# A change to a kernel

A Trainium2 kernel in Tile for eight cores. Each change is traced through the code before it is run; then its result is given, and at the end why.

## The inputs

From the reference program:

~~~python
kernel_name = 'mk_seq_postln_d1_jaxref_r8_c66989'
~~~

The reference program's inputs, by name, type and shape, before any split over the cores:

~~~text
L0_attn_x: bfloat16 [2, 1024, 128]
L0_attn_qkv_w: bfloat16 [384, 128]
L0_attn_qkv_b: bfloat16 [384]
L0_attn_out_w: bfloat16 [128, 128]
L0_attn_out_b: bfloat16 [128]
L0_ffn_ln1_weight: bfloat16 [128]
L0_ffn_ln1_bias: bfloat16 [128]
L0_ffn_ln2_weight: bfloat16 [128]
L0_ffn_ln2_bias: bfloat16 [128]
L0_ffn_qkv_weight: bfloat16 [256, 128]
L0_ffn_proj_weight: bfloat16 [128, 128]
L0_ffn_router_weight: bfloat16 [128, 8]
L0_ffn_moe_w1: bfloat16 [8, 128, 512]
L0_ffn_moe_w2: bfloat16 [8, 512, 128]
~~~

## The kernel

This version passes the check below.

~~~python
import numpy as np
import ml_dtypes
import concourse.bass as bass
import concourse.tile as tile
from concourse import mybir
from concourse.kernels.custom_comms.mesh import tile_mesh_allgather_device
F32 = mybir.dt.float32
BF16 = mybir.dt.bfloat16
ACTF = mybir.ActivationFunctionType
OP = mybir.AluOpType
AX = mybir.AxisListType
GROUPS = [list(range(8))]
EPS = 1e-5
CAP = 640.0
TINY = 2.0 ** -100
FAR = 2.0 ** -114
def input_shard_spec():
    return {}
def _slots(c):
    pair = (c & 4) | ((c & 2) ^ 2)
    quad = (c & 4) ^ 4
    return [c, c ^ 1, pair, pair + 1, quad, quad + 1, quad + 2, quad + 3]
def _tables():
    bf = ml_dtypes.bfloat16
    slopes = 0.5 ** np.arange(16, dtype=np.float64)
    idx = np.arange(128)
    eye = np.eye(128)
    upper = (idx[:, None] < idx[None, :]).astype(np.float64)
    center = eye - 1.0 / 128.0
    head = ((idx[:, None] // 8) == np.arange(16)[None, :]).astype(np.float64)
    first = np.concatenate([eye, head], axis=1).astype(bf)
    sq = np.concatenate([upper, np.ones((128, 128)), center], axis=1).astype(bf)
    dec = np.exp(-slopes[None, :, None] * np.abs(idx[:, None, None] - idx[None, None, :]))
    dec = dec.reshape(128, 2048).astype(bf)
    fq = np.stack([np.exp(-slopes[None, :] * (128 - idx[:, None])), np.exp(-slopes[None, :] * idx[:, None]), np.ones((128, 16))], axis=2)
    slope = np.broadcast_to(-slopes[None, :], (128, 16))
    key = np.broadcast_to(idx[None, :], (128, 128))
    stat = np.concatenate([fq.reshape(128, 48), slope, key], axis=1).astype(np.float32)
    per = np.zeros((8, 128, 224 + 16), np.float32)
    for c in range(8):
        f = np.zeros((128, 7, 16, 2))
        for t, j in enumerate(_slots(c)[1:]):
            if j > c:
                f[:, t, :, 0] = np.exp(-slopes[None, :] * (128 * (j - c - 1) + idx[:, None]))
            else:
                f[:, t, :, 1] = np.exp(-slopes[None, :] * (128 * (c - j) - idx[:, None]))
        per[c, :, :224] = f.reshape(128, 224)
        per[c, :, 224:232] = (np.arange(8) < c).astype(np.float32)
        per[c, :, 232:240] = 128 * (c - np.array(_slots(c)))[None, :] + idx[:, None]
    return first, sq, dec, stat, per
def kernel(tc, ins, outs):
    nc = tc.nc
    out = outs[0]
    ins = {k: v[:] for k, v in ins.items()}
    x = ins["L0_attn_x"]
    first_np, sq_np, dec_np, stat_np, per_np = _tables()
    first_d = nc.inline_tensor(first_np, name="tab_first")
    sq_d = nc.inline_tensor(sq_np, name="tab_sq")
    dec_d = nc.inline_tensor(dec_np, name="tab_dec")
    stat_d = nc.inline_tensor(stat_np, name="tab_stat")
    per_d = nc.inline_tensor(per_np, name="tab_per")
    pid = nc.sync.partition_id()
    PE, ACT, DVE, POOL = (mybir.EngineType.PE, mybir.EngineType.Activation, mybir.EngineType.DVE, mybir.EngineType.Pool)
    with (
        nc.allow_non_contiguous_dma("small vectors"),
        nc.allow_low_precision("bf16 matmul operands"),
        tc.sbuf_pool(name="const", bufs=1) as cp,
        tc.sbuf_pool(name="work", bufs=2) as wp,
        tc.sbuf_pool(name="probs", bufs=8) as pp,
        tc.psum_pool(name="ps_s", bufs=2) as ps_s,
        tc.psum_pool(name="ps_a", bufs=2) as ps_a,
        tc.psum_pool(name="ps_m", bufs=2) as ps_m,
    ):
        consts = {}
        def ct(shape, dt, name):
            if name not in consts:
                consts[name] = cp.tile(shape, dt, name=name)
            return consts[name]
        again = []
        def wt(shape, dt, name):
            return wp.tile(shape, dt, name=name, tag=name)
        def mt(shape, dt, name):
            if again:
                return ps_s.tile(shape, dt, name=name, tag="s")
            return ps_m.tile(shape, dt, name=name, tag="m")
        first = ct([128, 144], BF16, "first")
        nc.scalar.dma_start(out=first[:], in_=first_d[:])
        ident, head = first[:, 0:128], first[:, 128:144]
        qw_n = ct([128, 3, 128], BF16, "qw_n")
        nc.scalar.dma_start(out=qw_n[:], in_=ins["L0_attn_qkv_w"].rearrange("(a p) d -> p a d", p=128))
        qbr = ct([1, 16, 3, 8], BF16, "qbr")
        nc.scalar.dma_start(out=qbr[:].rearrange("p h e d -> p (h e d)"), in_=ins["L0_attn_qkv_b"].unsqueeze(0))
        sq = ct([128, 384], BF16, "sq")
        nc.scalar.dma_start(out=sq[:], in_=sq_d[:])
        upper, ones, center = (sq[:, i * 128:(i + 1) * 128] for i in range(3))
        c2 = (pid & 4) + 2 - (pid & 2)
        c4 = 4 - (pid & 4)
        c1 = (pid & 6) + 1 - (pid & 1)
        xo_n = [ct([128, 128], BF16, f"xo_n{b}") for b in range(2)]
        nc.sync.dma_start(out=xo_n[0][:], in_=x[0, bass.ds(pid * 128, 128), :])
        xn1 = ct([128, 2, 128], BF16, "xn1")
        nc.sync.dma_start(out=xn1[:], in_=x[:, bass.ds(c1 * 128, 128), :].rearrange("b p d -> p b d"))
        xn2 = [ct([128, 2, 128], BF16, f"xn2{b}") for b in range(2)]
        xn4 = [ct([128, 4, 128], BF16, f"xn4{b}") for b in range(2)]
        per = ct([128, 240], F32, "per")
        dec = ct([128, 2, 1024], BF16, "dec")
        for b in range(2):
            nc.sync.dma_start(out=xn2[b][:], in_=x[b, bass.ds(c2 * 128, 256), :].rearrange("(n p) d -> p n d", p=128))
            if b == 0:
                nc.sync.dma_start(out=per[:], in_=per_d[bass.ds(pid, 1)].rearrange("o p f -> (o p) f"))
                nc.sync.dma_start(out=dec[:].rearrange("p a f -> p (a f)"), in_=dec_d[:])
            nc.sync.dma_start(out=xn4[b][:], in_=x[b, bass.ds(c4 * 128, 512), :].rearrange("(n p) d -> p n d", p=128))
            if b == 0:
                nc.sync.dma_start(out=xo_n[1][:], in_=x[1, bass.ds(pid * 128, 128), :])
        stat = ct([128, 192], F32, "stat")
        nc.sync.dma_start(out=stat[:], in_=stat_d[:])
        rows = ct([4, 128], BF16, "rows")
        for r, nm in enumerate(["L0_ffn_ln1_weight", "L0_ffn_ln1_bias", "L0_ffn_ln2_weight", "L0_ffn_ln2_bias"]):
            nc.sync.dma_start(out=rows[r:r + 1, :], in_=ins[nm].unsqueeze(0))
        orow = ct([1, 128], BF16, "orow")
        nc.sync.dma_start(out=orow[:], in_=ins["L0_attn_out_b"].unsqueeze(0))
        ow_n = ct([128, 128], BF16, "ow_n")
        nc.sync.dma_start(out=ow_n[:], in_=ins["L0_attn_out_w"])
        w2_n = ct([128, 2, 128], BF16, "w2_n")
        nc.sync.dma_start(out=w2_n[:], in_=ins["L0_ffn_qkv_weight"].rearrange("(a p) d -> p a d", p=128))
        pw_n = ct([128, 128], BF16, "pw_n")
        nc.sync.dma_start(out=pw_n[:], in_=ins["L0_ffn_proj_weight"])
        rw_b = ct([128, 8], BF16, "rw_b")
        nc.sync.dma_start(out=rw_b[:], in_=ins["L0_ffn_router_weight"])
        m1 = ct([128, 8, 512], BF16, "m1")
        nc.sync.dma_start(out=m1[:], in_=ins["L0_ffn_moe_w1"].rearrange("e d f -> d e f"))
        m2 = ct([128, 8, 4, 128], BF16, "m2")
        nc.sync.dma_start(out=m2[:], in_=ins["L0_ffn_moe_w2"].rearrange("e (c p) d -> p e c d", p=128))
        fq = stat[:, 0:48].rearrange("p (h s) -> p h s", s=3)
        slope, keypos = stat[:, 48:64], stat[:, 64:192]
        qpos = per[:, 232:240]
        ftab = per[:, 0:224].rearrange("p (t h s) -> p t h s", t=7, h=16)
        before = per[:, 224:232]
        xTo = [ct([128, 128], BF16, f"xTo{b}") for b in range(2)]
        xTg = [{1: ct([128, 1, 128], BF16, f"xTa{b}"), 2: ct([128, 2, 128], BF16, f"xTb{b}"), 4: ct([128, 4, 128], BF16, f"xTc{b}")} for b in range(2)]
        kTg = [{0: ct([128, 1, 128], BF16, f"kTo{b}"), 1: ct([128, 1, 128], BF16, f"kTa{b}"), 2: ct([128, 2, 128], BF16, f"kTb{b}"), 4: ct([128, 4, 128], BF16, f"kTc{b}")} for b in range(2)]
        qx = [[ct([128, 8, 128], BF16, f"qx{b}{g}") for g in range(2)] for b in range(2)]
        v0 = [ct([128, 16, 9], BF16, f"v0{b}") for b in range(2)]
        vv = [[ct([128, 16, 19], BF16, f"vv{b}_{t}") for t in range(1, 8)] for b in range(2)]
        vr = [[v[:, :, 1:19].rearrange("p h (s d) -> p h s d", s=2) for v in vb] for vb in vv]
        flags = ct([128, 2, 17], BF16, "flags")
        wT = ct([128, 3, 16, 8], BF16, "wT")
        wqT, wkT, wvT = (wT[:, i].rearrange("p h d -> p (h d)") for i in range(3))
        hm = ct([128, 16, 128], BF16, "hm")
        mhalf = ct([128, 1], F32, "mhalf")
        one_sq = ct([128, 128], BF16, "one_sq")
        qbp = ct([128, 3, 16, 8], BF16, "qbp")
        btm = ct([128, 128], BF16, "btm")
        fin = [ct([128, 128], BF16, f"fin{b}") for b in range(2)]
        gat = [ct([128, 8, 128], BF16, f"gat{b}") for b in range(2)]
        idf = ct([128, 128], F32, "idf")
        cenf = ct([128, 128], F32, "cenf")
        qs_ = {}
        L = {}
        acc, oo = {}, {}
        SCALE = float(1 / np.sqrt(8.0))
        def xt_of(b, k):
            return xTo[b][:].unsqueeze(1) if k == 0 else xTg[b][k][:]
        def copy(eng, dst, src):
            if eng is nc.scalar:
                nc.scalar.activation(dst, src, ACTF.Identity)
            else:
                eng.tensor_copy(dst, src)
        def load_x(b, k, eng):
            n = max(k, 1)
            src = {0: xo_n[b][:].unsqueeze(1), 1: xn1[:, b:b + 1, :], 2: xn2[b][:], 4: xn4[b][:]}[k]
            p1 = mt([128, n, 128], BF16, "ps_xt")
            for i in range(n):
                nc.tensor.transpose(p1[:, i, :], src[:, i, :], ident)
            copy(eng, xt_of(b, k), p1[:])
        def make_k(b, k, eng):
            n = max(k, 1)
            p2 = mt([128, n, 128], F32, "ps_k")
            nc.tensor.matmul(p2[:].rearrange("p n j -> p (n j)"), wkT, xt_of(b, k).rearrange("p n j -> p (n j)"), start=True, stop=True)
            copy(eng, kTg[b][k][:], p2[:])
        def make_q(b, eng):
            p3 = mt([128, 128], F32, "ps_q")
            nc.tensor.matmul(p3[:], wqT, xTo[b][:], start=True, stop=False)
            nc.tensor.matmul(p3[:], qbp[:, 0].rearrange("p h d -> p (h d)"), one_sq[:], start=False, stop=True)
            qs = qs_[b] = ct([128, 128], BF16, f"qs{b}")
            if eng is nc.scalar:
                nc.scalar.activation(qs[:], p3[:], ACTF.Identity, scale=SCALE)
            else:
                nc.vector.tensor_scalar(qs[:], p3[:], SCALE, None, op0=OP.mult)
        def make_qx(b, g, lo=0, hi=8):
            nc.vector.tensor_tensor(qx[b][g][:, lo:hi], qs_[b][:].unsqueeze(1).broadcast_to([128, hi - lo, 128]), hm[:, 8 * g + lo:8 * g + hi], op=OP.mult)
        def make_v(b, ts, eng):
            p4 = mt([128, len(ts), 16, 8], F32, "ps_v")
            for i, t in enumerate(ts):
                k = 0 if t == 0 else 1 if t == 1 else 2 if t < 4 else 4
                nc.tensor.matmul(p4[:, i].rearrange("p h d -> p (h d)"), xt_of(b, k)[:, t - k, :], wvT, start=True, stop=True)
            if eng is nc.gpsimd:
                vf = wt([128, 2, 16, 8], F32, "vf")
                nc.vector.tensor_copy(vf[:, 0:len(ts)], p4[:])
                p4 = vf
            for i, t in enumerate(ts):
                if t == 0:
                    nc.vector.tensor_copy(v0[b][:, :, 0:8], p4[:, i])
                else:
                    eng.tensor_tensor(
                        vr[b][t - 1][:, :, :, 0:8],
                        p4[:, i].unsqueeze(2).broadcast_to([128, 16, 2, 8]),
                        ftab[:, t - 1].unsqueeze(3).broadcast_to([128, 16, 2, 8]),
                        op=OP.mult)
        def kblock(b, t):
            k = 0 if t == 0 else 1 if t == 1 else 2 if t < 4 else 4
            return kTg[b][k][:, t - k, :]
        chunks = [(0, t, g) for t in range(8) for g in range(2)] + [(1, t, g) for g in range(2) for t in range(8)]
        prob, raw = {}, {}
        def score(i):
            b, t, g = chunks[i]
            sp = ps_s.tile([128, 2, 512], F32, name="sp", tag="s")
            for j in range(2):
                nc.tensor.matmul(sp[:, j, :], kblock(b, t), qx[b][g][:, 4 * j:4 * j + 4, :].rearrange("p s n -> p (s n)"), start=True, stop=True)
            pr = prob[i] = pp.tile([128, 8, 128], BF16, name="pr", tag="pr")
            nc.scalar.activation(pr[:].rearrange("p h n -> p (h n)"), sp[:].rearrange("p r n -> p (r n)"), ACTF.Exp, bias=-25.0)
        def decay(i):
            b, t, g = chunks[i]
            pd = wt([128, 8, 128], BF16, "pd")
            nc.vector.tensor_mul(pd[:].rearrange("p h n -> p (h n)"), prob[i][:].rearrange("p h n -> p (h n)"), dec[:, g, :])
            raw[i], prob[i] = prob[i], pd
        def apply_v(i):
            b, t, g = chunks[i]
            pr = prob.pop(i)
            key = (b, g if b else 0)
            fresh = key not in acc
            if fresh:
                acc[key] = ps_a.tile([128, 16 if b == 0 else 8, 28], F32, name=f"acc{b}{key[1]}", tag="a")
            out_a, off = acc[key], 8 * key[1]
            for hh in range(8):
                h = 8 * g + hh
                if t == 0:
                    nc.tensor.matmul(out_a[:, h - off, 19:28], pr[:, hh, :], v0[b][:, h, :], start=(fresh and hh == 0), stop=False, skip_group_check=True)
                    if h == 0:
                        nc.tensor.matmul(out_a[:, 0, 0:1], raw[i][:, 0, :], one_sq[:, 0:1], start=False, stop=False, skip_group_check=True)
                else:
                    nc.tensor.matmul(out_a[:, h - off, 0:19], pr[:, hh, :], vv[b][t - 1][:, h], start=(fresh and hh == 0), stop=(t == 7), skip_group_check=True)
        def finish_attn(b, h0, n):
            a = acc[b, h0 // 8][:, 0:n]
            if b not in oo:
                oo[b] = ct([128, 16, 8], BF16, f"o{b}")
            k = 2 if n == 16 else 3
            t1 = wt([128, n, k, 9], F32, f"t1_{n}")
            nc.vector.tensor_tensor(t1[:], a[:, :, 1:1 + 9 * k].rearrange("p h (s d) -> p h s d", s=k),
                                    fq[:, h0:h0 + n, 0:k].unsqueeze(3).broadcast_to([128, n, k, 9]), op=OP.mult)
            t2 = wt([128, n, 9], F32, f"t2_{n}")
            if n == 16:
                nc.vector.tensor_add(t2[:], t1[:, :, 0, :], a[:, :, 19:28])
                nc.vector.tensor_add(t2[:], t2[:], t1[:, :, 1, :])
            else:
                nc.vector.tensor_reduce(t2[:], t1[:].rearrange("p h s d -> p h d s"), axis=AX.X, op=OP.add)
            rc = wt([128, n, 1], F32, f"rc_{n}")
            nc.vector.reciprocal(rc[:], t2[:, :, 8:9])
            nc.vector.tensor_tensor(oo[b][:, h0:h0 + n, :], t2[:, :, 0:8], rc[:].broadcast_to([128, n, 8]), op=OP.mult)
            low = wt([128, n, 1], F32, f"low_{n}")
            def check():
                nc.vector.tensor_scalar(low[:], a[:, :, 0:1], FAR, TINY, op0=OP.mult, op1=OP.add)
                nc.vector.tensor_tensor(flags[:, b, h0:h0 + n].unsqueeze(2), low[:], t2[:, :, 8:9], op=OP.is_le)
                if h0 + n == 16:
                    nil = wt([128, 128], BF16, "nil")
                    nc.vector.tensor_scalar(nil[:], oo[b][:].rearrange("p h d -> p (h d)"), 0.0, 1.0, op0=OP.mult, op1=OP.add, accum_out=flags[:, b, 16:17])
            return check
        def exact_attention():
            xs = ct([128, 2, 8, 128], BF16, "ex_x")
            ks = ct([128, 2, 8, 128], BF16, "ex_k")
            qs = ct([128, 2, 16, 128], BF16, "ex_q")
            os = ct([128, 2, 16, 8], BF16, "ex_o")
            vs = ct([128, 8, 128], BF16, "ex_v")
            dist = ct([128, 8, 128], F32, "ex_dist")
            nc.vector.tensor_tensor(dist[:], keypos.unsqueeze(1).broadcast_to([128, 8, 128]), qpos.unsqueeze(2).broadcast_to([128, 8, 128]), op=OP.subtract)
            nc.vector.scalar_tensor_tensor(dist[:], dist[:], -1.0, dist[:], op0=OP.mult, op1=OP.max)
            for b in range(2):
                for k in (0, 1, 2, 4):
                    nc.gpsimd.tensor_copy(xs[:, b, k:k + max(k, 1), :], xt_of(b, k))
                    nc.gpsimd.tensor_copy(ks[:, b, k:k + max(k, 1), :], kTg[b][k][:])
                for g in range(2):
                    nc.gpsimd.tensor_copy(qs[:, b, 8 * g:8 * g + 8, :], qx[b][g][:])
            sc = ct([128, 1024], F32, "ex_s")
            pr = ct([128, 8, 128], BF16, "ex_p")
            prT = ct([128, 8, 128], BF16, "ex_pT")
            mx, sm, rc = (ct([128, 1], F32, f"ex_{n}") for n in ("mx", "sm", "rc"))
            with tc.For_i(0, 2, 1) as b:
                with tc.For_i(0, 8, 1) as t:
                    pv = ps_s.tile([128, 128], F32, name="ex_pv", tag="s")
                    nc.tensor.matmul(pv[:], xs[:, bass.ds(b, 1), bass.ds(t, 1), :].rearrange("p a o j -> p (a o j)"), wvT, start=True, stop=True)
                    nc.vector.tensor_copy(vs[:, bass.ds(t, 1), :].rearrange("p o d -> p (o d)"), pv[:])
                with tc.For_i(0, 16, 1) as h:
                    sp = ps_s.tile([128, 2, 512], F32, name="ex_sp", tag="s")
                    for j in range(2):
                        nc.tensor.matmul(sp[:, j, :], qs[:, bass.ds(b, 1), bass.ds(h, 1), :].rearrange("p a o n -> p (a o n)"), ks[:, bass.ds(b, 1), 4 * j:4 * j + 4, :].rearrange("p a t n -> p (a t n)"), start=True, stop=True)
                    nc.vector.scalar_tensor_tensor(sc[:], dist[:].rearrange("p t j -> p (t j)"), slope[:, bass.ds(h, 1)], sp[:].rearrange("p a f -> p (a f)"), op0=OP.mult, op1=OP.add)
                    nc.vector.tensor_reduce(mx[:], sc[:], axis=AX.X, op=OP.max)
                    nc.vector.tensor_scalar(mx[:], mx[:], -1.0, None, op0=OP.mult)
                    nc.scalar.activation(pr[:].rearrange("p t j -> p (t j)"), sc[:], ACTF.Exp, bias=mx[:], accum_out=sm[:])
                    pT = ps_s.tile([128, 8, 128], BF16, name="ex_pt", tag="s")
                    for t in range(8):
                        nc.tensor.transpose(pT[:, t, :], pr[:, t, :], ident)
                    nc.vector.tensor_copy(prT[:], pT[:])
                    po = ps_s.tile([128, 8], F32, name="ex_po", tag="s")
                    for t in range(8):
                        nc.tensor.matmul(po[:], prT[:, t, :], vs[:, t, bass.ds(8 * h, 8)], start=(t == 0), stop=(t == 7))
                    nc.vector.reciprocal(rc[:], sm[:])
                    nc.vector.tensor_scalar(os[:, bass.ds(b, 1), bass.ds(h, 1), :].rearrange("p a o d -> p (a o d)"), po[:], rc[:], None, op0=OP.mult)
            for b in range(2):
                nc.vector.tensor_copy(oo[b][:], os[:, b])
        sound = ct([1, 1], mybir.dt.int32, "sound")
        verdict = []
        def count_flags():
            pf = mt([128, 34], F32, "ps_flags")
            nc.tensor.matmul(pf[:], ones, flags[:].rearrange("p b f -> p (b f)"), start=True, stop=True)
            same = wt([1, 34], F32, "same")
            nc.vector.tensor_scalar(same[:], pf[0:1, :], 128.0, 1.0, op0=OP.is_equal, op1=OP.min, accum_out=sound[:])
        def load_flags():
            verdict.append(nc.values_load(sound[:], min_val=0, max_val=1))
        def guard():
            with tc.If(verdict[0] == 0):
                again.append(True)
                exact_attention()
                chain = post_attn(0)
                next(chain)
                pre_y(0)
                for _ in chain:
                    pass
                gate_tanh(0)
                for e2 in range(3):
                    gemm1(0, e2)
                pre_y(1)
                chain = post_attn(1)
                for _ in range(3):
                    next(chain)
                again.clear()
        def late1():
            psr = mt([128, 8], BF16, "ps_rows")
            nc.tensor.transpose(psr[:, 0:4], rows[:], ident[0:4, 0:4])
            cols = ct([128, 4], F32, "cols")
            nc.vector.tensor_copy(cols[:], psr[:, 0:4])
            L["l1w"], L["l1b"], L["l2w"], L["l2b"] = (cols[:, i:i + 1] for i in range(4))
            bb = L["bb"] = ct([128, 128], BF16, "bb")
            nc.gpsimd.tensor_copy(bb[:], L["l1b"].broadcast_to([128, 128]))
            rwf = L["rwf"] = ct([128, 8], F32, "rwf")
            nc.gpsimd.tensor_copy(rwf[:], rw_b[:])
            lbb = L["lbb"] = ct([128, 128], F32, "lbb")
            nc.gpsimd.tensor_copy(lbb[:], L["l2b"].broadcast_to([128, 128]))
        def dummy(n):
            w = ps_s.tile([128, 512], F32, name="wps", tag="s")
            nc.tensor.matmul(w[:, 0:n], warm[:, 0:128], warm[:, 0:n], start=True, stop=True)
        def late_bv():
            bvp = mt([128, 1], F32, "ps_bv")
            nc.tensor.matmul(bvp[:], qbp[:, 2].rearrange("p h d -> p (h d)"), one_sq[:, 0:1], start=True, stop=True)
            bvb = L["bvb"] = ct([128, 1], BF16, "bvb")
            nc.vector.tensor_copy(bvb[:], bvp[:])
        def late2():
            p = mt([128, 4, 128], BF16, "ps_lw")
            for i, w in enumerate([ow_n[:], pw_n[:], w2_n[:, 0, :], w2_n[:, 1, :]]):
                nc.tensor.transpose(p[:, i, :], w, ident)
            lw = L["lw"] = ct([128, 4, 128], BF16, "lw")
            nc.vector.tensor_copy(lw[:], p[:])
            L["woT"] = lw[:, 0, :]
        def scale_weights():
            w2T = L["w2T"] = L["lw"][:, 2:4, :].rearrange("p a c -> p (a c)")
            wp = L["wpT"] = ct([128, 128], BF16, "wpTh")
            nc.gpsimd.tensor_scalar(wp[:], L["lw"][:, 1, :], 0.5, None, op0=OP.mult)
            w2s = L["w2s"] = ct([128, 256], BF16, "w2s")
            nc.vector.tensor_scalar(w2s[:], w2T, L["l1w"], None, op0=OP.mult)
            rws = L["rws"] = ct([128, 8], F32, "rws")
            nc.vector.tensor_scalar(rws[:], rw_b[:], L["l2w"], None, op0=OP.mult)
        def late3():
            bb, w2T, w2s = L["bb"], L["w2T"], L["w2s"]
            pb = mt([128, 256], F32, "ps_b")
            nc.tensor.matmul(pb[:], bb[:], w2T, start=True, stop=True)
            b2 = L["b2"] = ct([128, 8, 4, 8], F32, "b2")
            nc.vector.tensor_copy(b2[:].rearrange("p g e d -> p (g e d)"), pb[:])
            pc = mt([128, 256], F32, "ps_c")
            nc.tensor.matmul(pc[:], center, w2s[:], start=True, stop=True)
            w2c = L["w2c"] = ct([128, 256], BF16, "w2c")
            nc.vector.tensor_copy(w2c[:], pc[:])
        def late4():
            pt = mt([1, 128], F32, "ps_t")
            nc.tensor.matmul(pt[:], L["bvb"][:], L["woT"], start=True, stop=True)
            nc.vector.tensor_tensor(btm[0:1, :], pt[:], orow[:], op=OP.add)
        def late5():
            rwf, rws, lbb = L["rwf"], L["rws"], L["lbb"]
            pr = mt([128, 2, 8], F32, "ps_rw")
            nc.tensor.matmul(pr[:, 0, :], cenf[:], rws[:], start=True, stop=True)
            nc.tensor.matmul(pr[:, 1, :], lbb[:], rwf[:], start=True, stop=True)
            rwc = ct([128, 2, 8], F32, "rwc")
            nc.vector.tensor_copy(rwc[:], pr[:])
            L["rwc"], L["lb"] = rwc[:, 0, :], rwc[:, 1, :]
        def var_of(src, name):
            st = wt([128, 6], F32, "st")
            nc.vector.bn_stats(st[:], src)
            mv = ct([128, 2], F32, "mv" + name)
            return st, mv
        def rsqrt(mv, name, a, c):
            ve = wt([128, 1], F32, "ve" + name)
            nc.vector.tensor_scalar(ve[:], mv[:, 1:2], a, c, op0=OP.mult, op1=OP.add)
            rs = ct([128, 1], F32, "rs" + name)
            nc.gpsimd.tensor_tensor(rs[:], ve[:], mhalf[:], op=OP.pow)
            return rs
        S_ = {0: {}, 1: {}}
        def pre_y(b):
            pyy = S_[1]["py"] if again and b == 1 else mt([128, 2, 128], F32, "ps_y")
            xo = xTo[b][:]
            nc.tensor.matmul(pyy[:, 0, :], xo, ident, start=True, stop=False, skip_group_check=True)
            nc.tensor.matmul(pyy[:, 0, :], one_sq[:], btm[:], start=False, stop=False, skip_group_check=True)
            nc.tensor.matmul(pyy[:, 1, :], ident, xo, start=False, stop=False, skip_group_check=True)
            nc.tensor.matmul(pyy[:, 1, :], btm[:], one_sq[:], start=False, stop=False, skip_group_check=True)
            S_[b]["py"] = pyy
        def post_attn(b):
            S = S_[b]
            late_act = nc.scalar if b == 1 else nc.vector
            p = mt([128, 128], BF16, "ps_oT")
            nc.tensor.transpose(p[:], oo[b][:].rearrange("p h d -> p (h d)"), ident)
            oT = wt([128, 128], BF16, "oT")
            nc.vector.tensor_copy(oT[:], p[:])
            yield
            pyy = S["py"]
            nc.tensor.matmul(pyy[:, 0, :], oT[:], L["woT"], start=False, stop=False, skip_group_check=True)
            nc.tensor.matmul(pyy[:, 1, :], L["woT"], oT[:], start=False, stop=True, skip_group_check=True)
            py, pyT = pyy[:, 0, :], pyy[:, 1, :]
            st, mv = var_of(py, f"a{b}")
            yT = wt([128, 128], BF16, "yT")
            nc.vector.tensor_copy(yT[:], pyT)
            nc.vector.bn_aggr(mv[:], st[:])
            rs1 = rsqrt(mv, f"n{b}", 1.0 + EPS, EPS * EPS)
            rs0 = rsqrt(mv, f"a{b}", 1.0, EPS)
            yield
            pq = S["pq"] = S["pq"] if again and b == 1 else mt([128, 256], F32, "ps_q2")
            nc.tensor.matmul(pq[:], yT[:], L["w2c"][:], start=True, stop=True)
            yield
            q2 = ct([128, 8, 4, 8], F32, f"q2_{b}")
            bias = L["b2"] if b == 0 else S_[0]["b2"]
            nc.vector.scalar_tensor_tensor(q2[:].rearrange("p g e d -> p (g e d)"), pq[:], rs1[:], bias[:].rearrange("p g e d -> p (g e d)"), op0=OP.mult, op1=OP.add)
            o2 = wt([128, 8, 2, 8], BF16, "o2")
            x1 = S["x1"] = ct([128, 128], F32, f"x1_{b}")
            if b == 0:
                nc.vector.tensor_scalar(o2[:], q2[:, :, 3:4, :].broadcast_to([128, 8, 2, 8]), 2.0, None, op0=OP.mult)
                nc.vector.tensor_scalar(x1[:], py, mv[:, 0:1], rs0[:], op0=OP.subtract, op1=OP.mult)
                v02 = S["v02"] = ct([128, 8, 1, 8], F32, "v02")
                nc.gpsimd.tensor_scalar(v02[:], q2[:, :, 3:4, :], 2.0, None, op0=OP.mult)
                b21 = S["b2"] = ct([128, 8, 4, 8], F32, "b21")
                nc.gpsimd.tensor_copy(b21[:, :, 0:2, :], L["b2"][:, :, 0:2, :])
                nc.gpsimd.tensor_tensor(b21[:, :, 2:4, :], L["b2"][:, :, 2:4, :], q2[:, :, 2:4, :], op=OP.subtract)
            else:
                pr2 = wt([128, 8, 2, 8], F32, "pr2")
                nc.vector.tensor_tensor(pr2[:], q2[:, :, 0:2, :], q2[:, :, 2:3, :].broadcast_to([128, 8, 2, 8]), op=OP.mult)
                vm = wt([128, 8, 1, 8], F32, "vm")
                nc.gpsimd.tensor_tensor(vm[:], q2[:, :, 3:4, :], S_[0]["v02"][:], op=OP.add)
                d = wt([128, 8, 2], F32, "d")
                nc.vector.tensor_reduce(d[:], pr2[:], axis=AX.X, op=OP.add)
                th = S["th"] = wt([128, 8, 2], F32, "th")
                nc.scalar.activation(th[:], d[:], ACTF.Tanh, scale=float(0.5 / np.sqrt(8.0)))
                nc.vector.tensor_scalar(x1[:], py, mv[:, 0:1], rs0[:], op0=OP.subtract, op1=OP.mult)
                yield
                tm = wt([128, 8, 2, 8], F32, "tm")
                nc.vector.tensor_tensor(tm[:], q2[:, :, 3:4, :].broadcast_to([128, 8, 2, 8]), th[:].unsqueeze(3).broadcast_to([128, 8, 2, 8]), op=OP.mult)
                nc.vector.tensor_tensor(o2[:], tm[:], vm[:].broadcast_to([128, 8, 2, 8]), op=OP.add)
            yield
            ph = mt([128, 2, 128], F32, "ps_h")
            nc.tensor.matmul(ph[:, 0, :], idf[:], x1[:], start=True, stop=False, skip_group_check=True)
            if b == 0:
                yield
            nc.tensor.matmul(ph[:, 1, :], x1[:], idf[:], start=False, stop=False, skip_group_check=True)
            p = mt([128, 128], BF16, "ps_o2T")
            nc.tensor.transpose(p[:], o2[:].rearrange("p g j d -> p (g j d)"), ident)
            o2T = wt([128, 128], BF16, "o2T")
            nc.vector.tensor_copy(o2T[:], p[:])
            yield
            nc.tensor.matmul(ph[:, 0, :], o2T[:], L["wpT"][:], start=False, stop=False, skip_group_check=True)
            nc.tensor.matmul(ph[:, 1, :], L["wpT"][:], o2T[:], start=False, stop=True, skip_group_check=True)
            hh, hhT = ph[:, 0, :], ph[:, 1, :]
            st, mv = var_of(hh, f"b{b}")
            nc.vector.bn_aggr(mv[:], st[:])
            rs = rsqrt(mv, f"b{b}", 1.0, EPS)
            hT = wt([128, 128], F32, "hT")
            copy(late_act, hT[:], hhT)
            yield
            base = S["base"] = ct([128, 128], F32, f"base_{b}")
            z = wt([128, 128], BF16, "z")
            pl = mt([128, 8], F32, "ps_l")
            nc.tensor.matmul(pl[:], hT[:], L["rwc"], start=True, stop=True)
            nc.vector.tensor_scalar(z[:], hh, mv[:, 0:1], rs[:], op0=OP.subtract, op1=OP.mult)
            if b == 0:
                nc.vector.tensor_add(base[:], hh, x1[:])
            yield
            p = mt([128, 128], BF16, "ps_zT") if b == 0 else ps_s.tile([128, 128], BF16, name="ps_zT1", tag="s")
            nc.tensor.transpose(p[:], z[:], ident)
            lg = ct([128, 8], F32, f"lg{b}")
            nc.vector.scalar_tensor_tensor(lg[:], pl[:], rs[:], L["lb"], op0=OP.mult, op1=OP.add)
            mx = wt([128, 8], F32, "mx")
            nc.vector.max(mx[:], lg[:])
            x2 = S["x2"] = ct([128, 128], BF16, f"x2_{b}")
            if b == 1:
                nc.scalar.activation(x2[:], p[:], ACTF.Identity, scale=L["l2w"], bias=L["l2b"])
            selb = ct([128, 8], BF16, f"selb{b}")
            nc.vector.tensor_scalar(selb[:], lg[:], mx[:, 1:2], None, op0=OP.is_ge)
            if b == 0:
                nc.vector.tensor_scalar(x2[:], p[:], L["l2w"], L["l2b"], op0=OP.mult, op1=OP.add)
            ng = ct([128, 1], F32, f"ng{b}")
            nc.vector.tensor_scalar(ng[:], mx[:, 0:1], mx[:, 1:2], -0.5, op0=OP.add, op1=OP.mult)
            S["lg"], S["ng"] = lg, ng
            yield
            pc = mt([128, 2, 8], F32, "ps_cnt")
            nc.tensor.matmul(pc[:, 1, :], ones, selb[:], start=True, stop=True)
            nc.tensor.matmul(pc[:, 0, :], upper, selb[:], start=True, stop=True)
            cnt = ct([128, 8], BF16, f"cnt_{b}")
            nc.vector.tensor_copy(cnt[:], pc[:, 1, :])
            pos = ct([128, 8], F32, f"pos_{b}")
            nc.vector.tensor_copy(pos[:], pc[:, 0, :])
            if b == 1:
                nc.vector.tensor_add(base[:], hh, x1[:])
            S["pos"], S["selb"] = pos, selb
            yield
        def send_counts(b):
            cnt = ct([128, 8], BF16, f"cnt_{b}")
            every = S_[b]["every"] = ct([128, 8, 8], BF16, f"every_{b}")
            tile_mesh_allgather_device(tc, every[:], cnt[:], "R p f -> S p R f", replica_groups=GROUPS)
        def gate_tanh(b):
            tw = S_[b]["tw"] = ct([128, 8], F32, f"tw{b}")
            nc.scalar.activation(tw[:], S_[b]["lg"][:], ACTF.Tanh, bias=S_[b]["ng"][:])
        def after_first_batch():
            pos = S_[1]["pos"]
            nc.vector.tensor_add(pos[:], pos[:], S_[0]["total"][:])
        def gates(b):
            S = S_[b]
            w = S["w"] = ct([128, 8], F32, f"w_{b}")
            nc.vector.tensor_scalar(w[:], S["tw"][:], 0.5, 0.5, op0=OP.mult, op1=OP.add)
            nc.vector.tensor_mul(w[:], w[:], S["selb"][:])
        def weights(b):
            S = S_[b]
            tmp = wt([128, 8, 8], F32, "rtmp")
            nc.vector.tensor_tensor(tmp[:], S["every"][:].rearrange("p r e -> p e r"), before.unsqueeze(1).broadcast_to([128, 8, 8]), op=OP.mult)
            r0 = wt([128, 8], F32, "r0")
            nc.vector.tensor_reduce(r0[:], tmp[:], axis=AX.X, op=OP.add)
            if b == 0:
                r1 = ct([128, 8], F32, "r1")
                nc.vector.tensor_reduce(r1[:], S["every"][:].rearrange("p r e -> p e r"), axis=AX.X, op=OP.add)
                S["total"] = r1
            S["r0"] = r0
        def weights2(b):
            S = S_[b]
            r0 = S["r0"]
            pf = wt([128, 8], F32, "pf")
            nc.vector.tensor_add(pf[:], S["pos"][:], r0[:])
            wk = S["wk"] = ct([128, 8], F32, f"wk_{b}")
            nc.vector.scalar_tensor_tensor(wk[:], pf[:], CAP, S["w"][:], op0=OP.is_lt, op1=OP.mult)
        hid, up = {}, {}
        def gemm1(b, e2):
            g = ps_s.tile([128, 2, 4, 128], F32, name="g", tag="s")
            for j in range(2):
                for c in range(4):
                    nc.tensor.matmul(g[:, j, c, :], m1[:, 2 * e2 + j, 128 * c:128 * c + 128], S_[b]["x2"][:], start=True, stop=True)
            if (b, e2) not in hid:
                hid[b, e2] = pp.tile([128, 2, 4, 128], BF16, name="ac", tag="ac")
            ac = hid[b, e2]
            nc.scalar.activation(ac[:].rearrange("p j c n -> p (j c n)"), g[:].rearrange("p j c n -> p (j c n)"), ACTF.Gelu)
        def gemm2(b, e2, js=(0, 1)):
            if (b, e2) in up:
                pass
            elif b == 1:
                pool, tag = (ps_a, "a") if e2 < 2 else (ps_m, "m")
                up[b, e2] = pool.tile([128, 2, 128], F32, name="ps_e1", tag=tag)[:]
            elif e2 % 2 == 0:
                p = ps_a.tile([128, 4, 128], F32, name="ps_e", tag="a")
                up[b, e2], up[b, e2 + 1] = p[:, 0:2, :], p[:, 2:4, :]
            p = up[b, e2]
            for j in js:
                for c in range(4):
                    nc.tensor.matmul(p[:, j, :], hid[b, e2][:, j, c, :], m2[:, 2 * e2 + j, c, :], start=(c == 0), stop=(c == 3))
        def combine(b, e):
            S = S_[b]
            if e == 0:
                S["am"], S["an"] = ct([128, 128], F32, f"am_{b}"), ct([128, 128], F32, f"an_{b}")
            src, w = up[b, e // 2][:, e % 2, :], S["wk"][:, e:e + 1]
            if e == 1:
                nc.vector.tensor_scalar(S["an"][:], src, w, None, op0=OP.mult)
                return
            dst = S["an"] if e in (3, 5) else S["am"]
            prev = S["base"] if e == 0 else dst
            nc.vector.scalar_tensor_tensor(dst[:], src, w, prev[:], op0=OP.mult, op1=OP.add)
            if e == 5:
                nc.vector.tensor_add(S["am"][:], S["am"][:], S["an"][:])
        def final_stats(b):
            am = S_[b]["am"]
            st, mv = var_of(am[:], f"c{b}")
            nc.vector.bn_aggr(mv[:], st[:])
            S_[b]["mv"], S_[b]["rs"] = mv, rsqrt(mv, f"c{b}", 1.0, EPS)
        def final_out(b):
            S = S_[b]
            nc.vector.tensor_scalar(fin[b][:], S["am"][:], S["mv"][:, 0:1], S["rs"][:], op0=OP.subtract, op1=OP.mult)
            tile_mesh_allgather_device(tc, gat[b][:], fin[b][:], "R (a n) d -> S (R a) n d", {"n": 8}, replica_groups=GROUPS)
            nc.sync.dma_start(out=out[b].rearrange("(p n) d -> p n d", n=8), in_=gat[b][:])
        def keep_warm(n):
            w = ps_s.tile([128, 512], F32, name="wps", tag="s")
            for _ in range(n):
                nc.tensor.matmul(w[:], warm[:, 0:128], warm[:], start=True, stop=True)
        with tc.manual_schedule(engines={PE, ACT, DVE, POOL}):
            warm = ct([128, 512], BF16, "warm")
            nc.vector.memset(warm[:], 0.0)
            nc.vector.memset(qbp[:], 0.0)
            nc.vector.memset(btm[:], 0.0)
            nc.gpsimd.memset(one_sq[:], 1.0)
            nc.gpsimd.memset(mhalf[:], -0.5)
            keep_warm(6)
            nc.vector.tensor_copy(hm[:, 0:8], head[:, 0:8].unsqueeze(2).broadcast_to([128, 8, 128]))
            nc.vector.tensor_copy(qbp[0:1], qbr[:].rearrange("p h e d -> p e h d"))
            nc.gpsimd.tensor_copy(hm[:, 8:16], head[:, 8:16].unsqueeze(2).broadcast_to([128, 8, 128]))
            ps = mt([128, 3, 128], BF16, "ps_qw")
            for a in range(3):
                nc.tensor.transpose(ps[:, a, :], qw_n[:, a, :], ident)
            nc.vector.tensor_copy(wT[:], ps[:].rearrange("p a c -> p (a c)").rearrange("p (h e d) -> p e h d", e=3, d=8))
            for b in range(2):
                nc.gpsimd.memset(v0[b][:, :, 8:9], 1.0)
                for t in range(1, 8):
                    nc.gpsimd.memset(vv[b][t - 1][:, :, 0:1], 1.0)
            for b in range(2):
                for t in range(1, 8):
                    nc.gpsimd.tensor_copy(vr[b][t - 1][:, :, :, 8:9], ftab[:, t - 1].unsqueeze(3))
            nc.gpsimd.tensor_copy(idf[:], ident)
            nc.gpsimd.tensor_copy(cenf[:], center)
            load_x(0, 0, nc.scalar)
            dummy(256)
            make_q(0, nc.scalar)
            make_k(0, 0, nc.scalar)
            dummy(256)
            make_qx(0, 0, 0, 4)
            make_qx(0, 0, 4, 8)
            load_x(0, 1, nc.scalar)
            dummy(128)
            score(0)
            make_qx(0, 1)
            make_k(0, 1, nc.vector)
            chain0 = post_attn(0)
            chk = []
            V1 = nc.gpsimd
            stages = {
                0: lambda: (make_v(0, [0], nc.vector), load_x(0, 2, nc.vector)),
                1: lambda: (make_k(0, 2, nc.vector), make_v(0, [1], nc.vector)),
                2: lambda: (load_x(0, 4, nc.vector), decay(0)),
                3: lambda: (make_v(0, [2, 3], nc.vector), decay(1)),
                4: lambda: make_k(0, 4, nc.vector),
                5: lambda: make_v(0, [4, 5], nc.vector),
                6: lambda: make_v(0, [6, 7], nc.vector),
                7: lambda: (load_x(1, 0, nc.vector), load_x(1, 1, nc.vector)),
                8: lambda: (make_k(1, 0, nc.vector), make_q(1, nc.vector)),
                9: lambda: (load_x(1, 2, nc.vector), make_k(1, 1, nc.vector), make_qx(1, 0)),
                10: lambda: (make_k(1, 2, nc.vector), make_v(1, [0], nc.vector)),
                11: lambda: (load_x(1, 4, nc.vector), make_v(1, [1], V1)),
                12: lambda: (make_v(1, [2, 3], V1), late1(), make_qx(1, 1)),
                13: lambda: make_k(1, 4, nc.vector),
                14: lambda: (make_v(1, [4, 5], V1), late2()),
                15: lambda: (make_v(1, [6, 7], V1), late_bv(), scale_weights()),
                16: lambda: late3(),
                17: lambda: (late4(), chk.append(finish_attn(0, 0, 16))),
                18: lambda: (late5(), chk.pop()()),
                19: lambda: (next(chain0), pre_y(0)),
                20: lambda: (next(chain0), decay(16)),
                21: lambda: next(chain0),
                22: lambda: next(chain0),
                23: lambda: next(chain0),
                24: lambda: next(chain0),
                25: lambda: (next(chain0), decay(24)),
                26: lambda: chk.append(finish_attn(1, 0, 8)),
                27: lambda: (next(chain0), chk.pop()()),
                28: lambda: next(chain0),
                29: lambda: next(chain0),
                30: lambda: pre_y(1),
            }
            ready = {}
            for i in range(32):
                ready.setdefault(i + {0: 4, 1: 5, 16: 6, 24: 3}.get(i, 1), []).append(i)
            for i in range(32):
                if i + 1 < 32:
                    score(i + 1)
                for j in ready.get(i, []):
                    apply_v(j)
                if i in stages:
                    stages[i]()
            keep_warm(2)
            apply_v(31)
            check1 = finish_attn(1, 8, 8)
            gemm1(0, 0)
            gate_tanh(0)
            gemm1(0, 1)
            chain1 = post_attn(1)
            next(chain1)
            check1()
            next(chain1)
            gemm1(0, 2)
            count_flags()
            next(chain1)
            load_flags()
            guard()
            send_counts(0)
            next(chain1)
            gates(0)
            gemm1(0, 3)
            gemm2(0, 0)
            next(chain1)
            next(chain1)
            weights(0)
            weights2(0)
            next(chain1)
            gemm2(0, 1)
            combine(0, 0)
            combine(0, 1)
            next(chain1)
            gemm2(0, 2)
            gemm2(0, 3, (0,))
            next(chain1)
            gemm2(0, 3, (1,))
            gate_tanh(1)
            combine(0, 2)
            next(chain1)
            send_counts(1)
            gemm1(1, 0)
            gemm1(1, 1)
            gemm1(1, 2)
            gemm2(1, 0)
            gemm1(1, 3)
            for e2 in range(1, 4):
                gemm2(1, e2)
            for e in range(3, 8):
                combine(0, e)
            after_first_batch()
            gates(1)
            final_stats(0)
            weights(1)
            weights2(1)
            combine(1, 0)
            combine(1, 1)
            final_out(0)
            for e in range(2, 8):
                combine(1, e)
            final_stats(1)
            final_out(1)
~~~

## The check

Each version is built for the chip and then run in the instruction-level simulator with its race detector on. The run must end, and the outputs must be finite and agree with the reference within bounds. A version can fail by a data race, a semaphore race, a deadlock, NaN or inf, wrong values, a read of memory that it has not written, or a refusal by the build. The simulator fills memory that was never written with NaN and refuses most reads of bytes that still belong to an earlier tile. Tile gives a tile its slot at its first write; tiles of one tag take their slots in the order in which the code first writes them, while other ready work may be reordered; a deadlock over slots is found when the kernel is built.

## Change 1, to the kernel above

~~~diff
--- before.py
+++ after.py
@@ -366,7 +366,7 @@
             wp = L["wpT"] = ct([128, 128], BF16, "wpTh")
             nc.gpsimd.tensor_scalar(wp[:], L["lw"][:, 1, :], 0.5, None, op0=OP.mult)
             w2s = L["w2s"] = ct([128, 256], BF16, "w2s")
-            nc.vector.tensor_scalar(w2s[:], w2T, L["l1w"], None, op0=OP.mult)
+            nc.vector.tensor_scalar(w2s[:], w2T, L["l1w"], float((1.0 + EPS) ** -0.5), op0=OP.mult, op1=OP.mult)
             rws = L["rws"] = ct([128, 8], F32, "rws")
             nc.vector.tensor_scalar(rws[:], rw_b[:], L["l2w"], None, op0=OP.mult)
         def late3():
@@ -397,10 +397,8 @@
             mv = ct([128, 2], F32, "mv" + name)
             return st, mv
         def rsqrt(mv, name, a, c):
-            ve = wt([128, 1], F32, "ve" + name)
-            nc.vector.tensor_scalar(ve[:], mv[:, 1:2], a, c, op0=OP.mult, op1=OP.add)
             rs = ct([128, 1], F32, "rs" + name)
-            nc.gpsimd.tensor_tensor(rs[:], ve[:], mhalf[:], op=OP.pow)
+            nc.gpsimd.tensor_scalar(rs[:], mv[:, 1:2], c / a, -0.5, op0=OP.add, op1=OP.pow)
             return rs
         S_ = {0: {}, 1: {}}
         def pre_y(b):
@@ -580,10 +578,10 @@
             if e == 1:
                 nc.vector.tensor_scalar(S["an"][:], src, w, None, op0=OP.mult)
                 return
-            dst = S["an"] if e in (3, 5) else S["am"]
+            dst = S["an"] if e % 2 else S["am"]
             prev = S["base"] if e == 0 else dst
             nc.vector.scalar_tensor_tensor(dst[:], src, w, prev[:], op0=OP.mult, op1=OP.add)
-            if e == 5:
+            if e == 7:
                 nc.vector.tensor_add(S["am"][:], S["am"][:], S["an"][:])
         def final_stats(b):
             am = S_[b]["am"]
@@ -592,7 +590,12 @@
             S_[b]["mv"], S_[b]["rs"] = mv, rsqrt(mv, f"c{b}", 1.0, EPS)
         def final_out(b):
             S = S_[b]
-            nc.vector.tensor_scalar(fin[b][:], S["am"][:], S["mv"][:, 0:1], S["rs"][:], op0=OP.subtract, op1=OP.mult)
+            if b == 0:
+                off = wt([128, 1], F32, "off")
+                nc.gpsimd.tensor_scalar(off[:], S["mv"][:, 0:1], S["rs"][:], -1.0, op0=OP.mult, op1=OP.mult)
+                nc.scalar.activation(fin[b][:], S["am"][:], ACTF.Identity, scale=S["rs"][:], bias=off[:])
+            else:
+                nc.vector.tensor_scalar(fin[b][:], S["am"][:], S["mv"][:, 0:1], S["rs"][:], op0=OP.subtract, op1=OP.mult)
             tile_mesh_allgather_device(tc, gat[b][:], fin[b][:], "R (a n) d -> S (R a) n d", {"n": 8}, replica_groups=GROUPS)
             nc.sync.dma_start(out=out[b].rearrange("(p n) d -> p n d", n=8), in_=gat[b][:])
         def keep_warm(n):
~~~

### Trace

1. The hunks in order.
 - `scale_weights`: `w2s` gains an immediate, `(1.0 + EPS) ** -0.5`, on VectorE.
 - `rsqrt`: the `"ve" + name` work tiles and a VectorE op go. One GpSimd `tensor_scalar` with `add` then `pow` reads `mv[:, 1:2]` and writes `rs`; `mhalf` loses its reader.
 - `combine`: odd experts go to `an`, even ones to `am`, and the merge moves from e == 5 to e == 7.
 - `final_out`: for b == 0 a new work tile `off` (tag "off", [128,1] F32) is written on GpSimd, and `fin[0]` is written by a ScalarE Identity instead of by VectorE. b == 1 is unchanged.

2. `w2s` and the algebra. The old `rs1` was (var·(1+EPS) + EPS²)^-0.5, from `rsqrt(mv, f"n{b}", 1.0 + EPS, EPS * EPS)`. The new one is (var + EPS²/(1+EPS))^-0.5, larger by (1+EPS)^0.5. Does the compensation reach exactly the users of `rs1`? `rs1` has one reader, `scalar_tensor_tensor(q2..., pq[:], rs1[:], bias...)`. There `pq` is `yT` times `w2c`, and `w2c` is `center` applied to `w2s`. The bias `b2` comes from `matmul(pb[:], bb[:], w2T, ...)`, with the unscaled `w2T`, and is added after the product. So the factor 0.999995 lands on the scaled term only. `w2s` has no other reader.

3. Precision of that factor. `w2s` is BF16, whose step is thousands of times coarser than 5e-6, so most elements round back to the old value. The factor may be lost, leaving a relative error near 5e-6 in one term, and a few elements near a rounding edge may move one bf16 step. Neither is of a size to matter beside the bf16 operands already used. The op has a [P,1] pointer scalar and an immediate; the `ng` line, `mx[:, 0:1], mx[:, 1:2], -0.5`, mixes them in the same way on VectorE.

4. The other `rsqrt` calls ("a", "b", "c") have a = 1.0 and c = EPS, so c/a = 1e-5 and the result is (var + EPS)^-0.5, as before. The router's statistics for "b" use the same formula, so selection and positions do not move through this op. The "n" constant is about 1e-10, which fp32 represents; var is nonnegative, so the pow has a positive base.

5. Operands of the new GpSimd op. `mv` is a `ct` tile in SBUF, written by `nc.vector.bn_aggr(mv[:], st[:])`. Is it written before each `rsqrt` call? In `post_attn`, `bn_aggr(mv[:], st[:])` stands above `rs1` and `rs0`; for "b" it stands above `rs`; `final_stats` has it above its call. No PSUM operand is involved, which matters because the Trainium skill's PSUM page bars GpSimd from PSUM. The `pow` op already runs on GpSimd in the removed line, `nc.gpsimd.tensor_tensor(..., op=OP.pow)`, and two-immediate `tensor_scalar` is elementwise. The skill does not list which ALU ops GpSimd's `tensor_scalar` takes; the printed lines show the op on the engine and the instruction form on the engine, separately.

6. Synchronisation around it. The old chain was VectorE `bn_aggr` to VectorE `ve` to GpSimd. The new one is VectorE `bn_aggr` to GpSimd, a tracked read of `mv`. Rewrites of `mv` happen when `guard` reruns `post_attn` on the same named const tiles; that write follows the GpSimd read as a tracked write-after-read. No hand semaphore was attached to `ve`. `manual_schedule` keeps program order per engine: GpSimd runs `rs1`, then `rs0`, each waiting only on earlier VectorE work, and `q2` waits on `rs1`. No cycle forms. `mhalf` is still written by `memset` and merely unread.

7. `combine`, b = 0, by hand. e=0: am = base + w0·u0. e=1: an = w1·u1, returning early. e=2: am += u2. e=3: an += u3. e=4: am += u4. e=5: an += u5, no merge. e=6: am += u6. e=7: an += u7, then am = am + an. The total is base plus eight terms. Is 7 always called before the statistics? For b=0, `for e in range(3, 8)` precedes `final_stats(0)`; for b=1, `for e in range(2, 8)` precedes `final_stats(1)`. In both, e=0 creates `am` and `an`, and e=1 gives `an` its first write before e=3 reads it. The PSUM reads of `up[b, e // 2]` keep their order, so slot releases for tags "a" and "m" come at the same ops.

8. `final_out(0)` values. `off` = mean·rs·(-1). The ScalarE page gives func(scale·in + bias), so `fin[0]` = am·rs − mean·rs = (am − mean)·rs. Cancellation costs only fp32 rounding before a bf16 output. `scale` and `bias` as [128,1] pointers with Identity already occur in the `x2` line for b == 1, `scale=L["l2w"], bias=L["l2b"]`. `off` is written in full, 128 rows of one element, just before its reader; `mv` and `rs` come from `final_stats(0)`, called earlier.

9. Could the move to ScalarE or GpSimd block a queue? GpSimd holds `rs` "c0" then `off`, both needing only batch 0's results. ScalarE's preceding work is the Gelu for `gemm1(1, 3)`; its `g` slot depends on PE and ScalarE work already ahead of `final_out(0)`. That Gelu needs nothing from `fin[0]`. After it ScalarE has only this activation in the printed tail. VectorE goes on with `combine(1, 2)` without waiting for `fin[0]`. The wait graph runs one way.

10. The gather. `fin[0]` is now produced by ScalarE and handed to `tile_mesh_allgather_device` as a tile access, so its read depends on the tracked writer whichever engine that is. The helper's body is left out; its other uses take VectorE-written tiles. Does batch 1 share storage? `fin[1]` and `gat[1]` have their own names, and "off" is allocated once.

11. Weighing. Algebra, sums and initialisation close by hand, and no cycle or unordered pair appears. The riskiest new access is GpSimd reading `mv[:, 1:2]` directly with the fused `add`/`pow`; the preceding `bn_aggr(mv[:], st[:])` supplies the bytes and a tracked dependency orders it. What remains open is a builder restriction on that fused form. The forecast is a pass.

Verdict before the run: it passes the check (chance of passing: 86 in 100).

### Result

The version was refused by the build.

~~~text
AssertionError: tensor_scalar on nc.gpsimd: op0=add and op1=pow must each be one of bypass, add, subtract, mult, max, min, is_equal, is_gt, is_ge, is_le, is_lt, the Pool engine's TENSOR_SCALAR op set (neuron-cc: NCC_IXCG966 "Instruction engine check failed (Pool)"; a bit-vector op pair is a Vector-engine-only form there, NCC_IBIR766). not_equal and the bit-vector ops run on nc.vector.tensor_scalar; divide, pow, mod and abs_max on neither engine's tensor_scalar
~~~

## Trying a fix

The message refuses a `tensor_scalar` on `nc.gpsimd` with op0=add and op1=pow. It lists the Pool engine's ops for that form, which include add and mult, and says that pow is taken by neither engine's `tensor_scalar`. The only such line is in `rsqrt`, where change 1 fused `c / a` and the exponent -0.5. The removed line ran pow as a GpSimd `tensor_tensor` against `mhalf`, a different form. A repair can supply (var + c/a)^-0.5 with pow outside `tensor_scalar`; moving the fused line to VectorE would not help, since the message bars pow there too. Keeping the add on GpSimd and restoring the `tensor_tensor` pow also keeps the VectorE op removed, as the change intended. The other new `tensor_scalar` lines, for `off` and `w2s`, use mult twice, so they do not repeat the slip.

~~~diff
--- before.py
+++ after.py
@@ -399,5 +399,7 @@
         def rsqrt(mv, name, a, c):
             rs = ct([128, 1], F32, "rs" + name)
-            nc.gpsimd.tensor_scalar(rs[:], mv[:, 1:2], c / a, -0.5, op0=OP.add, op1=OP.pow)
+            ve = wt([128, 1], F32, "ve" + name)
+            nc.gpsimd.tensor_scalar(ve[:], mv[:, 1:2], c / a, None, op0=OP.add)
+            nc.gpsimd.tensor_tensor(rs[:], ve[:], mhalf[:], op=OP.pow)
             return rs
         S_ = {0: {}, 1: {}}
~~~

Add is in the list of the message, and the pow line passed in the kernel before the change, so the refusal should go. The `ve` tiles had the same shapes and tags there, so space does not grow beyond `off`. Tile orders add before pow on `ve`. The remaining risk is a fault hidden by the build stop, such as the pointer and immediate mix in `off` on GpSimd or a value drift; both look small. Chance of passing: 90 in 100.

The patched version was refused by the build.

~~~text
(TensorScalarPtr: I-1050)Source Kernel "test_kernel:timed_kernel"File "kernel.py",line 317 [INTERNAL_ERROR] [NCC_IXCG995] DveReadAccumulator output must be a floating-point type, but it is Dtype::int32 - Please open a support ticket at https:/issues/new. You may also be able to obtain more information using the 'XLA_IR_DEBUG' and 'XLA_HLO_DEBUG' environment variables.
~~~

### A second try, on top of the first

The first fault is gone: the pow refusal no longer appears, and another one shows. NCC_IXCG995 at line 317 says that the DveReadAccumulator output must be floating-point but is int32. Counted from the hunk header at 366, line 317 is the `tensor_scalar` in `count_flags`, whose `accum_out=sound[:]` writes the [1, 1] int32 tile. The Trainium skill's page on DVE scalar operands says that accumulator reads reject int32. Neither change 1 nor the first try touches this line, and the printed code does not show why the kernel before them passed with it. The repair can accumulate in F32 and still give `values_load` an integer, so an F32 tile and a `tensor_copy` into `sound` serve. The other `accum_out` targets are `flags`, BF16, and `sm`, F32.

~~~diff
--- before.py
+++ after.py
@@ -315,5 +315,7 @@
             nc.tensor.matmul(pf[:], ones, flags[:].rearrange("p b f -> p (b f)"), start=True, stop=True)
             same = wt([1, 34], F32, "same")
-            nc.vector.tensor_scalar(same[:], pf[0:1, :], 128.0, 1.0, op0=OP.is_equal, op1=OP.min, accum_out=sound[:])
+            sound_f = wt([1, 1], F32, "sound_f")
+            nc.vector.tensor_scalar(same[:], pf[0:1, :], 128.0, 1.0, op0=OP.is_equal, op1=OP.min, accum_out=sound_f[:])
+            nc.vector.tensor_copy(sound[:], sound_f[:])
         def load_flags():
             verdict.append(nc.values_load(sound[:], min_val=0, max_val=1))
~~~

The accumulator now leaves a floating-point 0 or 1, and the copy turns it exactly into the int32 that `load_flags` reads. Tile orders both VectorE lines and the load. The patch adds one small work tile and one VectorE op, with no wait cycle. A further refusal, perhaps over the pointer and immediate in `off`, could still be hidden, since each build stopped at one message. Chance of passing: 82 in 100.

The patched version passed the check.

The run confirms that both refusals are gone together; the patched version was not run on a chip. The patch cures the two faults for the check. It keeps the fused constant and the removed VectorE step, and gives up the single GpSimd op: `rsqrt` needs `ve` and `mhalf` again. No run tested the `sound_f` hunk alone, and why the unchanged int32 line passed earlier stays unexplained.

## Why change 1 failed

Two rules decide the case. The first comes from the build's assertion: the ops that a `tensor_scalar` may carry are fixed per engine, and an op that is legal in `tensor_tensor` need not be among them. Before the change `rsqrt` kept to this by giving the power a tensor operand. The assertion names no call site; the first `rsqrt` call that the code reaches likely raised it, and all calls share the form.

The second rule showed only when the first refusal was gone: by the message, a DveReadAccumulator output must be a floating-point type, so here the integer flag got a conversion after it. The refused line stood unchanged in the kernel that passed, so change 1 did not write this fault, and the runs do not show what protected the line there. They show that the build refused it in the first try and accepted the version with the F32 tile and the copy.

On a chip. The build refuses this version, so no program exists and nothing reaches a chip.

The trace in hindsight. Step 5 went wrong. It noted that "the printed lines show the op on the engine and the instruction form on the engine, separately", and step 11 still forecast a pass, leaving only "a builder restriction on that fused form" open. That assumed an op legal in `tensor_tensor` is legal in `tensor_scalar`. The step's premise was also loose: the two GpSimd `tensor_scalar` lines of the kernel before the change (`wp` and `v02`) each have one op, so the two-op form was not printed on that engine. The printed kernel held a hint: it fills a [128, 1] tile, `nc.gpsimd.memset(mhalf[:], -0.5)`, which only the old `rsqrt` reads, to give `pow` a tensor operand, where an immediate would have been simpler. No `tensor_scalar` in the passing kernel uses pow, on either engine. The hint should have lowered the forecast; the op list itself is printed only in the message.

Step 3 overstates one number: a bf16 step is 2^-8 to 2^-7 of the value, about 800 to 1600 times 5e-6 and not thousands of times, though its conclusion that most elements round back stands. The algebra of steps 2 and 4 and the sums of step 7 agree with the code. The patched version keeps the factor in `w2s`, the `c / a` constant, the `combine` change and the ScalarE `fin[0]`, and passed with them.

No step named the int32 accumulator. The line lay outside the change and had passed with the kernel, so nothing in the diff pointed to it.

To carry over. When a change moves an op into a `tensor_scalar`, as here from a GpSimd `tensor_tensor`, check the op against the op set of that instruction on that engine; `pow` in `tensor_tensor` does not license `pow` in `tensor_scalar`, and a constant tile such as `mhalf` kept only as an operand is a sign of it. A build that stops at its first refusal may hide another, even in an unchanged line.
